# A change to a kernel

A Trainium2 kernel in raw Bass. Each change is traced through the code before it is run; then its result is given, and at the end why.

## The inputs

The reference program's inputs, by name, type and shape:

~~~text
L0_attn_x: float32 [8, 512, 128]
L0_attn_Wq: float32 [128, 128]
L0_attn_Wk: float32 [128, 128]
L0_attn_Wv: float32 [128, 1024]
L0_attn_Wo: float32 [1024, 128]
L0_ffn_w_gate: float32 [128, 8]
L0_ffn_c_fc: float32 [8, 128, 384]
L0_ffn_c_proj: float32 [8, 192, 128]
L1_attn_Wq: float32 [128, 128]
L1_attn_Wk: float32 [128, 128]
L1_attn_Wv: float32 [128, 128]
L1_attn_Wb: float32 [4, 128]
L1_attn_Wdec: float32 [4, 128]
L1_attn_Wmix: float32 [4, 128]
L1_attn_mix_bias: float32 [4]
L1_attn_wq_conv: float32 [128, 4]
L1_attn_wk_conv: float32 [128, 4]
L1_attn_wv_conv: float32 [128, 4]
L1_attn_onorm_w: float32 [32]
L1_attn_Wo: float32 [128, 128]
L1_ffn_wqkv: float32 [2, 128, 1536]
L1_ffn_q_scale: float32 [2, 64]
L1_ffn_k_scale: float32 [2, 64]
L1_ffn_wo: float32 [2, 512, 128]
L1_ffn_ln_g: float32 [2, 128]
L1_ffn_ln_b: float32 [2, 128]
L1_ffn_w1: float32 [2, 128, 682]
L1_ffn_b1: float32 [2, 682]
L1_ffn_w2: float32 [2, 341, 128]
L1_ffn_b2: float32 [2, 128]
~~~

## The kernel

This version passes the check below. Parts that the changes do not touch are left out, as marked.

~~~python
from contextlib import ExitStack
import numpy as np
import concourse.bass as bass
from concourse import mybir
F32 = mybir.dt.float32
BF16 = mybir.dt.bfloat16
U32 = mybir.dt.uint32
ALU = mybir.AluOpType
ACT = mybir.ActivationFunctionType
AX_X = mybir.AxisListType.X
P = 128
B, T = 8, 512
NT = T // P
NTILE = B * NT
BANK = 512
# ... lines 16 to 24 left out
NCH = T // CH
SUB = 16
SUB_SLICES = (SUB + 1) // 3
DEPTH, H2, D2, WIN = 2, 8, 64, 64
G2 = H2 // 2
HH = H2 // 2
KX = P + WIN
QK = 2 * H2 * D2
HID = int(P * 4 * 2 / 3)
HCH = [(0, 128), (128, 128), (256, HID - 256)]
AREA_B = 17152
# ... lines 36 to 42 left out
C_IOTA = C_STRIP + 7 * 64
C_SEL = C_IOTA + 8
# ... lines 45 to 48 left out
def constants():
# ... lines 50 to 58 left out
    for half in range(2):
# ... lines 60 to 74 left out
    half = np.arange(0, D2, 2, dtype=np.float32)
    inv = (np.float32(1.0) / np.float32(10000.0) ** (half / np.float32(D2))).astype(np.float32)
# ... lines 77 to 81 left out
    cos, sin = np.cos(freqs), np.sin(freqs)
# ... lines 83 to 87 left out
def layer_norm_steps(nc, s, dve, x_tile, stats, moments, var_eps, rstd, out, tiles=NT, done=0):
    for t in range(tiles):
        nc.vector.bn_stats(stats[:, 6 * t:6 * t + 6], x_tile(t)).then_inc(s["stats"], 1)
    for t in range(tiles):
        dve.wait_ge(s["stats"], done * tiles + t + 1)
# ... lines 93 to 99 left out
def split_steps(nc, dve, s, rest, part, parts, view, half):
    for n in range(3):
# ... lines 102 to 104 left out
        nc.vector.tensor_copy(part, rest).then_inc(s["shift_part"], 1)
        dve.wait_ge(s["shift_part"], 3 * half + n + 1)
        nc.vector.tensor_copy(parts(n), view).then_inc(s["shift_parts"], 1)
        if n < 2:
            nc.vector.tensor_tensor(rest, rest, part, ALU.subtract).then_inc(s["shift_rest"], 1)
# ... lines 110 to 115 left out
def network(nc, ins, out):
    (x_in, w_q0, w_k0, w_v0, w_o0, w_gate, c_fc, c_proj, w_q1, w_k1, w_v1, w_beta, w_decay, w_mix, mix_bias,
     conv_q, conv_k, conv_v, onorm, w_o1, w_qkv, scales, w_oa, ln_g, ln_b, w_1, b_1, w_2, b_2, const_in) = ins
    with ExitStack() as ctx:
        def sb(name, cols, dt=F32, rows=P):
            return ctx.enter_context(nc.sbuf_tensor(name, [rows, cols], dt))
# ... lines 122 to 125 left out
        PS = ctx.enter_context(nc.psum_tensor("PS", [P, 8 * BANK], F32))
        def bank(k, a=0, b=BANK):
            return PS[:, BANK * k + a:BANK * k + b]
# ... lines 129 to 134 left out
        shift_d = nc.dram_tensor("shift_d", (2, 6, G0 // 2, T), BF16, kind="Internal").ap()
        cst = sb("cst", C_LOOP)
        ident = cst[:, C_ID:C_ID + P]
# ... lines 138 to 144 stand in the diff
        wo0 = sb("wo0", H0 * DV0)
        route_w = sb("route_w", 2 * NTILE)
        slot_from = sb("slot_from", 2 * NTILE, U32)
# ... lines 148 to 156 left out
        w1_sb = sb("w1_sb", DEPTH * 2 * HID)
        w2_sb = sb("w2_sb", DEPTH * 3 * P)
        b1_sb = sb("b1_sb", DEPTH * 6)
# ... lines 160 to 166 stand in the diff
        def taker(area, cols):
            at = [0]
            def take(n, dt=F32):
                n = n if dt != BF16 else n // 2
                at[0] += n
                if at[0] > cols:
                    raise ValueError("the area is too small")
                part = area[:, at[0] - n:at[0]]
                return part if dt == F32 else part.bitcast(dt)
            return take
        take = taker(area_b, AREA_B)
        hT = take(T)
        hs = take(T)
        s1 = take(T)
        v2 = take(NT * H2 * D2)
# ... lines 182 to 187 stand in the diff
        xnT_a = sb("xnT_a", T)
        stats_a = sb("stats_a", 6 * NT)
        moments_a = sb("moments_a", 2 * NT)
        var_eps_a = sb("var_eps_a", NT)
        rstd_a = sb("rstd_a", NT)
        squares2 = work_b[:, 0:QK]
# ... lines 194 to 213 stand in the diff
        rstd_b = sb("rstd_b", NT)
        N8 = NTILE * NE
        take = taker(area_b, AREA_B)
# ... lines 217 to 243 left out
        take = taker(area_b[:, AT_ROUTING:AREA_B], AREA_B - AT_ROUTING)
# ... lines 245 to 248 left out
        take = taker(xn_all, NTILE * P)
# ... lines 250 to 254 left out
        take = taker(work_a, 17920)
# ... lines 256 to 284 left out
        take = taker(work_a, 17920)
# ... lines 286 to 292 left out
        low = take(3 * T)
# ... lines 294 to 310 left out
        A_NAMES = ("xT x from_b weight_b v v_act v_dve stacked scores max sum log "
                   "shift_rest shift_part shift_parts shiftT shiftT_copied shift_out shifted scoresT probs context ctxT "
                   "attn picked moe_half moe silu_moe gated x1").split()
        D_NAMES = ("stats moments variance rstd normed transposed T_copied qkv conv silu gates sigmoid squares sumsq root "
                   "inverse qk_n scaled ema_in ema rowsT rows_act kk low flipped low_out tri_in tri_zero sub_term sub_added tri_out "
# ... lines 316 to 323 stand in the diff
            raise ValueError("too few semaphores")
        sa = dict(zip(A_NAMES, pool))
        sd = dict(zip(D_NAMES, pool[len(A_NAMES):]))
        sb_ = dict(zip(B_NAMES, pool[len(A_NAMES) + len(D_NAMES):]))
        A_COUNTS = dict(xT=16, x=16, from_b=1, weight_b=1, v=2 * NT, v_act=NT, v_dve=NT, stacked=64, scores=3 * G0, max=4 * G0,
                        sum=8 * G0, log=2, shift_rest=6, shift_part=6, shift_parts=6, shiftT=2, shiftT_copied=2,
                        shift_out=32, shifted=64, scoresT=3 * G0, probs=3 * G0, context=3 * G0, ctxT=G0, attn=1, picked=1,
                        moe_half=2 * NT - 1, moe=NT, silu_moe=1, gated=1, x1=1)
        D_COUNTS = dict(stats=NT, moments=NT, variance=1, rstd=1, normed=NT, transposed=NT, T_copied=1, qkv=3, conv=12,
                        silu=3, gates=3, sigmoid=4, squares=2, sumsq=2, root=2, inverse=2, qk_n=2, scaled=2, ema_in=1,
                        ema=1, rowsT=3 * NT, rows_act=3, kk=2, low=8, flipped=3, low_out=32, tri_in=32, tri_zero=2,
# ... lines 335 to 337 left out
        PER_BATCH = dict(o_sq=1, o_ms=1, o_log=1, o_inverse=1, o_final=1, s1_mm=1, s1=1, yT=NT, shift_low=1, shift_high=2,
                         silu=1, product=1, final=1, hT_rows=1, hT_zero=1)
# ... lines 340 to 347 stand in the diff
                           zeros=1, cleared=16 * 9, presets=2, preset=64, scaled=2, converted=1, ready=1,
                           stats=NTILE, moments=NTILE, variance=B, rstd=B, normed=NTILE, transposed=B, T_copied=B,
# ... lines 350 to 357 left out
        if len(HEAD_COUNTS) > len(later) + len(spare):
            raise ValueError("too few semaphores for the head")
# ... lines 360 to 370 left out
        def maxes_done(m):
            return 4 * (m // 3) + (1, 3, 4)[m % 3]
# ... lines 373 to 378 stand in the diff
        def g32(ap):
            return ap.rearrange("p (n j) -> p n j", j=CH)
        def chunks(in_place=False):
            for t in range(NT):
                for a in range(16):
                    h, c = divmod(a, 4) if in_place else (a % 4, a // 4)
# ... lines 385 to 395 left out
        def half_rows(e):
            return slice(64 * e, 64 * e + 64)
        def limits(half, e, to, first, blocks, repeats=1):
            rows = strip16[half_rows(e), 64 * first:64 * (first + blocks)]
            if repeats > 1:
                rows = rows.unsqueeze(1).to_broadcast([64, repeats, 64 * blocks])
            return nc.tensor.matmul(to, pick16[half_rows(e), half * P:(half + 1) * P], rows, start=False, stop=True,
                                    tile_position=(64 * e, 0), skip_group_check=True)
        def attention_pe(pe, b):
# ... lines 405 to 419 left out
            def shifts_T(half, k):
                pe.wait_ge(sa["shift_parts"], ofa("shift_parts", 3 * half + 3))
                for i in range(NT):
                    a = (half * NT + i) * 3 * G0
                    last = nc.tensor.transpose(PS[0:3 * G0, k * BANK + i * P:k * BANK + (i + 1) * P],
                                               shift_parts0[:, a:a + 3 * G0], ident)
                last.then_inc(sa["shiftT"], 1)
            for m in range(UNITS):
# ... lines 428 to 439 left out
                for i in QTILES[u]:
                    n = (i + 1) * P
                    for e in range(2):
                        a = base + BANK * e + Q_AT[i]
                        nc.tensor.matmul(PS[:, a:a + n], qS[half_rows(e), g * T + i * P:g * T + (i + 1) * P],
                                         kS[half_rows(e), g * T:g * T + n], start=(i != 0), stop=False,
                                         tile_position=(64 * e, 0), skip_group_check=True)
# ... lines 447 to 449 left out
                for e in range(2):
                    to = bank(2 * (m % 2) + e, a, a + n * P)
                    if n > 1:
                        to = to.rearrange("p (n c) -> p n c", c=P)[:, :, 64:P]
                    else:
                        to = to[:, 64:P]
# ... lines 456 to 458 left out
            for m in range(UNITS + 1):
# ... lines 460 to 463 left out
                if m < UNITS:
# ... lines 465 to 472 left out
                    for j in KTILES[u]:
                        n = T - j * P
                        for e in range(2):
                            a = BANK * e + K_AT[j]
                            nc.tensor.matmul(PS[:, a:a + n], kS[half_rows(e), g * T + j * P:g * T + (j + 1) * P],
                                             qS[half_rows(e), g * T + j * P:(g + 1) * T], start=(j != 3), stop=False,
                                             tile_position=(64 * e, 0), skip_group_check=True)
                    n = len(KTILES[u])
                    for half in range(2):
                        for e in range(2):
                            if n > 1:
                                to = bank(e).rearrange("p (n c) -> p n c", c=P)[:, 0:3 * n - 2:3, :]
                                to = to if half else to[:, :, 0:64]
                            else:
                                to = bank(e, 0, (64, P)[half])
                            last = limits(half, e, to, (2, 1)[half], (1, 2)[half], n)
                    last.then_inc(sa["scoresT"], 1)
                if m:
# ... lines 491 to 499 left out
                    for j in KTILES[u]:
                        n = T - j * P
                        for e in range(2):
                            r, h = 64 * e, 2 * g + e
                            a = 1024 * ((m - 1) % 3) + (512, 512, 256)[u] * e + K_AT[j]
                            last = nc.tensor.matmul(PS[r:r + DV0, (2 + g % 2) * BANK + j * P:(3 + g % 2) * BANK],
                                                    v0[:, (j * H0 + h) * DV0:(j * H0 + h + 1) * DV0],
                                                    probsT[:, a:a + n], start=(j == 0), stop=(j == 2),
                                                    tile_position=(0, r), skip_group_check=True)
# ... lines 509 to 519 left out
        def delta_pe(pe, b):
# ... lines 521 to 582 left out
            for rc, blk, _, _, _ in chunks(in_place=True):
                last = nc.tensor.matmul(PS[rc, blk:blk + CH], level[rc, blk:blk + CH],
                                        inv_t[rc, blk:blk + CH], start=True, stop=True,
                                        tile_position=(rc.start, rc.start))
# ... lines 587 to 616 left out
            for x in range(2):
                pe.wait_ge(sd["step"], ofd("step", 2 * x + 2))
                pe.wait_ge(sd["n_kept"], ofd("n_kept", 2 * x + 2))
                for rc, blk, rh, tok, feat in chunks():
                    c = rc.start // 32
                    if c // 2 == x:
                        for n in range(2):
                            o = BANK * c + 256 + n * P + tok // P * CH
                            last = nc.tensor.matmul(PS[rh, o:o + CH], uw[rc, 2 * blk + n * CH:2 * blk + (n + 1) * CH],
                                                    low[rc, 2 * T + blk:2 * T + blk + CH],
                                                    start=(n == 0 and tok < P), stop=True,
                                                    tile_position=(rc.start, rh.start), skip_group_check=True)
                last.then_inc(sd["pu_mm"], 1)
            yield
            def read(n):
                t, c = divmod(n, 4)
                for h in range(H1):
                    rh = slice(32 * h, 32 * h + 32)
                    o = BANK * c + 256 + P + t * CH
                    last = nc.tensor.matmul(PS[rh, o:o + CH], state[rh, n * CH:(n + 1) * CH],
                                            read_out[rh, n * CH:(n + 1) * CH], start=False, stop=True,
                                            tile_position=(rh.start, rh.start), skip_group_check=True)
                return last
            late = [n for n in range(4, NCH) if n % 4 == 0 or n > 8 and n % 4 == 1]
            pe.wait_ge(sd["stepT"], ofd("stepT", 1))
            for n in range(1, NCH):
                pe.wait_ge(sd["state"], ofd("state", n))
                if n < NCH - 1:
                    for h in range(H1):
                        rh = slice(32 * h, 32 * h + 32)
                        last = nc.tensor.matmul(PS[rh, state_at(n)], stepT[rh, n * CH:(n + 1) * CH],
                                                state[rh, n * CH:(n + 1) * CH], start=False, stop=True,
                                                tile_position=(rh.start, rh.start), skip_group_check=True)
# ... lines 650 to 666 left out
            def shift_logs(half):
                at = slice(half * NT * G0, (half + 1) * NT * G0)
                act.wait_ge(sa["sum"], ofa("sum", (half + 1) * NT * G0))
                nc.scalar.activation(log_sums0[:, at], sums0[:, at], ACT.Ln).then_inc(sa["log"], 1)
            def shifts_copied(half, k):
                act.wait_ge(sa["shiftT"], ofa("shiftT", half + 1))
                nc.scalar.copy(shiftT0[0:3 * G0, half * T:(half + 1) * T], PS[0:3 * G0, k * BANK:(k + 1) * BANK]
                               ).then_inc(sa["shiftT_copied"], 1)
# ... lines 675 to 787 left out
            def shifts(half):
                at = slice(half * NT * G0, (half + 1) * NT * G0)
                to = shift_parts0[:, half * NT * 3 * G0:(half + 1) * NT * 3 * G0].rearrange(
                    "p (i e r g) -> p i r g e", e=2, r=3, g=G0 // 2)
                dve.wait_ge(sa["log"], ofa("log", half + 1))
                nc.vector.scalar_tensor_tensor(shift_rest0[:, at].rearrange("p (i h) -> p h i", h=G0),
                                               log_sums0[:, at].rearrange("p (h i) -> p h i", i=NT), -1.0,
                                               neg_max0[:, at].rearrange("p (h i) -> p h i", i=NT),
                                               ALU.mult, ALU.add).then_inc(sa["shift_rest"], 1)
                split_steps(nc, dve, sa, shift_rest0[:, at], shift_part0[:, at],
                            lambda n: to[:, :, n], shift_part0[:, at].rearrange("p (i g e) -> p i g e", i=NT, e=2), 2 * b + half)
# ... lines 799 to 824 left out
                    nc.vector.tensor_copy(ctx0T[:, g * T:(g + 1) * T], bank(2 + g % 2)).then_inc(sa["ctxT"], 1)
# ... lines 826 to 838 left out
        def delta_dve(dve, b):
# ... lines 840 to 931 left out
            for n in range(1, NCH):
                at = slice(n * CH, (n + 1) * CH)
# ... lines 934 to 1090 left out
        def local_pe(pe, b, l):
            s, past, once = sb_, counted(PER_LAYER, b * DEPTH + l, HEAD_ENDS), counted(PER_BATCH, b, HEAD_ENDS)
            y, out1 = ys[b % 2], out1s[b % 2]
            def fill(n):
                if b == B - 1:
                    for _ in range(n):
                        nc.tensor.matmul(bank(0), pick16[:, 0:P], strip16[:, 0:P].unsqueeze(1).to_broadcast([P, NT, P]),
                                         start=True, stop=True)
# ... lines 1099 to 1129 left out
            for t in range(NT + 1):
                if t < NT:
# ... lines 1132 to 1139 left out
                    for n in range(3):
                        if n < 2 and t:
                            pe.wait_ge(s["normed_qk"], past("normed_qk", 2 * (t - 1) + n + 1))
                        if n == 2 and t:
                            pe.wait_ge(s["v_copied"], past("v_copied", t))
                        if n == 2 and t >= 2:
                            pe.wait_ge(s["turned_k"], past("turned_k", t - 1))
# ... lines 1147 to 1154 left out
                        last = nc.tensor.matmul(bank(7, c * P, (c + 1) * P), out1[:, c * P:(c + 1) * P], wo1[:, :],
                                                start=True, stop=True)
                    last.then_inc(s["s1_mm"], 1)
# ... lines 1158 to 1169 stand in the diff
            for m in range(8):
                g, x = divmod(m, 2)
                if m >= 2:
                    fill(3)
                    pe.wait_ge(s["sum"], past("sum", 4 * (m - 1)))
                for i in (2 * x, 2 * x + 1):
                    n = Q2_KEYS[i]
                    for e in range(2):
                        a = (4 + 2 * x + e) * BANK + Q2_AT[i]
                        nc.tensor.matmul(PS[:, a:a + n], q2[half_rows(e), g * T + i * P:g * T + (i + 1) * P],
                                         k2[half_rows(e), g * T + (i + 1) * P - n:g * T + (i + 1) * P],
                                         start=(i % 2 == 0), stop=False, tile_position=(64 * e, 0),
                                         skip_group_check=True)
                for half in range(2):
                    for e in range(2):
                        to = bank(4 + 2 * x + e, 0, W2Q[x])
                        if x == 0:
                            last = limits(half, e, to, (0, 2)[half], 5)
                        else:
                            last = limits(half, e, to.rearrange("p (n c) -> p n c", c=KX), (2, 4)[half], 3, 2)
                last.then_inc(s["scores"], 1)
                yield
            for m in range(9):
# ... lines 1193 to 1241 stand in the diff
                            r = 64 * e
# ... lines 1243 to 1249 stand in the diff
                yield
            pe.wait_ge(s["ctxT"], past("ctxT", 4))
            for t in range(NT):
                for c in range(4):
                    k = l * 512 + c * P
                    last = nc.tensor.matmul(bank(4, t * P, (t + 1) * P), ctx2T[:, c * T + t * P:c * T + (t + 1) * P],
                                            w_oa_sb[:, k:k + P], start=(c == 0), stop=(c == 3))
            last.then_inc(s["wo"], 1)
            yield
            pe.wait_ge(s["y_new"], past("y_new", 1))
            upper = y[:, :].rearrange("p (t r d) -> p t r d", r=2, d=64)[:, :, 1, :]
            nc.tensor.matmul(bank(6, 0, 256), cst[:, C_STEP:C_STEP + P], upper, start=True, stop=True)
            nc.tensor.matmul(bank(6, 64, 256), cst[:, C_CORNER:C_CORNER + P], upper[:, 0:3, :],
                             start=False, stop=True, skip_group_check=True).then_inc(s["step_mm"], 1)
# ... lines 1264 to 1286 left out
            for c, (start, n) in enumerate(HCH):
# ... lines 1288 to 1291 left out
                for t in range(NT):
                    o = bank(6, t * P, (t + 1) * P)
                    k = (l * 3 + c) * P
                    last = nc.tensor.matmul(o, glu[0:n, c * T + t * P:c * T + (t + 1) * P],
                                            w2_sb[0:n, k:k + P], start=(c == 0 and t == 0), stop=True,
                                            skip_group_check=True)
            last.then_inc(s["w2_mm"], 1)
            yield
        def local_act(act, b, l):
# ... lines 1301 to 1321 left out
            for t in range(NT + 1):
                if t < NT:
# ... lines 1324 to 1334 left out
                    nc.scalar.copy(v2[:, t * 512:(t + 1) * 512], bank(6)).then_inc(s["v_copied"], 1)
                    yield
                if t < NT:
                    for n in range(2):
                        at = slice((2 * t + n) * H2, (2 * t + n + 1) * H2)
                        act.wait_ge(s["clip"], past("clip", 2 * t + n + 1))
                        nc.scalar.activation(inv2[:, at], sumsq2[:, at], ACT.Ln).then_inc(s["log_ss"], 1)
                        act.wait_ge(s["log_ss"], past("log_ss", 2 * t + n + 1))
                        nc.scalar.activation(inv2[:, at], inv2[:, at], ACT.Exp, scale=-0.5).then_inc(s["inverse"], 1)
                if t == 0 and l == 0:
                    act.wait_ge(s["s1_mm"], once("s1_mm", 1))
                    nc.scalar.copy(s1[:, :], bank(7)).then_inc(s["s1"], 1)
                if t:
                    act.wait_ge(s["turn_q"], past("turn_q", t))
                    nc.scalar.copy(q2[:, :].rearrange("p (g c) -> p g c", c=T)[:, :, (t - 1) * P:t * P],
                                   bank(7).rearrange("p (g c) -> p g c", c=P)).then_inc(s["turned_q"], 1)
                    act.wait_ge(s["turn_k"], past("turn_k", t))
# ... lines 1352 to 1397 stand in the diff
            nc.scalar.copy(hs[:, :].rearrange("p (t r d) -> p t r d", r=2, d=64)[:, :, 0, :],
                           y[:, :].rearrange("p (t r d) -> p t r d", r=2, d=64)[:, :, 0, :]).then_inc(s["low"], 1)
# ... lines 1400 to 1417 left out
        def local_dve(dve, b, l):
            s, past, once = sb_, counted(PER_LAYER, b * DEPTH + l, HEAD_ENDS), counted(PER_BATCH, b, HEAD_ENDS)
            x1, y, out1 = x1s[b % 2], ys[b % 2], out1s[b % 2]
            def heads(buf, t):
                return buf[:, (t % 2) * QK:(t % 2 + 1) * QK].rearrange("p (n h d) -> p n h d", n=2, h=H2)
            def table(n, t):
                a = ((l * 4 + n) * NT + t) * D2
                return tables[:, a:a + D2]
            if l == 0:
                if b:
# ... lines 1428 to 1433 stand in the diff
                dve.wait_ge(s["hidden"], past("hidden"))
                nc.vector.memset(hT[64:P, 0:1], 0.0).then_inc(s["shift_high"], 1)
            yield
            def add_rotated(t):
                dve.wait_ge(s["sin"], past("sin", 4 * t + 4))
                dve.wait_ge(s["cos"], past("cos", 2 * (t + 1)))
                k = (t % 2) * QK + 512
                nc.vector.tensor_tensor(rot[:, k:k + 512], rot[:, k:k + 512], rot_sin[:, k:k + 512], ALU.add
                                        ).then_inc(s["rotated"], 1)
            for t in range(NT + 1):
                if t < NT:
                    for n in range(2):
                        at = slice((2 * t + n) * H2, (2 * t + n + 1) * H2)
# ... lines 1447 to 1451 left out
                        nc.vector.tensor_scalar(sumsq2[:, at], sumsq2[:, at], 1e-24, None, ALU.max).then_inc(s["clip"], 1)
# ... lines 1453 to 1455 left out
                    if t >= 2:
                        dve.wait_ge(s["sin"], past("sin", 4 * (t - 1)))
                        dve.wait_ge(s["cos"], past("cos", 2 * (t - 1)))
                        dve.wait_ge(s["turn_k"], past("turn_k", t - 1))
                    for n in range(2):
                        at = slice((2 * t + n) * H2, (2 * t + n + 1) * H2)
                        dve.wait_ge(s["inverse"], past("inverse", 2 * t + n + 1))
                        nc.vector.tensor_tensor(heads(normed2, t)[:, n], bank(4 + n).rearrange("p (h d) -> p h d", d=D2),
                                                inv2[:, at].unsqueeze(2).to_broadcast([P, H2, D2]), ALU.mult
                                                ).then_inc(s["normed_qk"], 1)
                        dve.wait_ge(s["normed_qk"], past("normed_qk", 2 * t + n + 1))
                        nc.vector.tensor_tensor(heads(rot, t)[:, n], heads(normed2, t)[:, n],
                                                table(2 * n, t).unsqueeze(1).to_broadcast([P, H2, D2]), ALU.mult
                                                ).then_inc(s["cos"], 1)
# ... lines 1470 to 1496 stand in the diff
                at = PS[:, (4 + 2 * x) * BANK:(6 + 2 * x) * BANK].rearrange("p (e c) -> p e c", e=2)
                to = neg_max2[:, 2 * g * NT:(2 * g + 2) * NT].rearrange("p (e i) -> p e i", e=2)
                if x == 0:
                    for i in range(2):
                        nc.vector.reduce_max(to[:, :, i], at[:, :, Q2_AT[i]:Q2_AT[i] + Q2_KEYS[i]], AX_X, negate=True
                                             ).then_inc(s["max"], 1)
# ... lines 1503 to 1516 stand in the diff
                    nc.vector.tensor_copy(ctx2T[:, g * T:(g + 1) * T], bank(6 + g % 2)).then_inc(s["ctxT"], 1)
                yield
            dve.wait_ge(s["wo"], past("wo", 1))
            nc.vector.tensor_tensor(y[:, :], y[:, :], bank(4), ALU.add).then_inc(s["y_new"], 1)
            yield
            dve.wait_ge(s["step_mm"], past("step_mm", 1))
            nc.vector.tensor_copy(hs[:, :].rearrange("p (t r d) -> p t r d", r=2, d=64)[:, :, 1, :],
                                  bank(6, 0, 256).rearrange("p (t d) -> p t d", d=64)).then_inc(s["high"], 1)
            dve.wait_ge(s["low"], past("low", 1))
            dve.wait_ge(s["high"], past("high", 1))
# ... lines 1527 to 1540 left out
            nc.vector.tensor_tensor(y[:, :], y[:, :], bank(6), ALU.add).then_inc(s["y_out"], 1)
            if l == DEPTH - 1:
                dve.wait_ge(s["silu"], once("silu", 1))
                nc.vector.tensor_tensor(final, final, s1[:, :], ALU.mult).then_inc(s["product"], 1)
# ... lines 1545 to 1548 left out
        def local_pool(gp, b, l):
# ... lines 1550 to 1557 left out
            for t in range(NT + 1):
# ... lines 1559 to 1562 left out
                if t >= 2:
                    gp.wait_ge(s["rotated"], past("rotated", t - 1))
                    gp.wait_ge(s["rotated_q"], past("rotated_q", t - 1))
                src, to = halves(normed2, t), halves(rot_sin, t)
                for n in range(2):
                    gp.wait_ge(s["normed_qk"], past("normed_qk", 2 * t + n + 1))
                    for r in range(2):
                        nc.gpsimd.tensor_tensor(
                            to[:, n, :, r, :], src[:, n, :, 1 - r, :],
                            table(2 * n + 1, t)[:, 32 * r:32 * r + 32].unsqueeze(1).to_broadcast([P, H2, 32]),
                            ALU.mult).then_inc(s["sin"], 1)
                    if n == 0:
                        gp.wait_ge(s["sin"], past("sin", 4 * t + 2))
                        gp.wait_ge(s["cos"], past("cos", 2 * t + 1))
                        k = (t % 2) * QK
                        nc.gpsimd.tensor_tensor(rot[:, k:k + 512], rot[:, k:k + 512], rot_sin[:, k:k + 512], ALU.add
                                                ).then_inc(s["rotated_q"], 1)
                yield
            for n in range(8 + 9 + 1):
                yield
            gp.wait_ge(s["variance"], past("variance", 1))
            nc.gpsimd.tensor_tensor(rstd_b[:, :], var_eps_b[:, :], minus_half[:, 0:NT], ALU.pow).then_inc(s["rstd"], 1)
            gp.wait_ge(s["low"], past("low", 1))
            gp.wait_ge(s["step_mm"], past("step_mm", 1))
            nc.gpsimd.tensor_tensor(y[:, :].rearrange("p (t f) -> p t f", f=P), y[:, :].rearrange("p (t f) -> p t f", f=P),
                                    b2_sb[:, l * P:(l + 1) * P].unsqueeze(1).to_broadcast([P, NT, P]), ALU.add
# ... lines 1589 to 1622 left out
        def head(c, n):
            return head_c[:, c - C_LOOP:c - C_LOOP + n]
# ... lines 1625 to 1837 left out
        def head_dve(dve):
# ... lines 1839 to 1843 left out
            def stats(b):
# ... lines 1845 to 1929 left out
            nc.vector.tensor_tensor(ranked[:, :], ranked[:, :], bank(7, 0, N8), ALU.add).then_inc(sh["rank"], 1)
            dve.wait_ge(sh["rank"], 2)
            for k in range(2):
                nc.vector.tensor_tensor(prod[:, k * N8:(k + 1) * N8], oh[:, k * N8:(k + 1) * N8], ranked[:, :],
                                        ALU.mult).then_inc(sh["prod"], 1)
# ... lines 1935 to 1939 left out
            nc.vector.scalar_tensor_tensor(slot_f[:, :], choice[:, :], float(CAP), pos[:, :],
                                           ALU.mult, ALU.add).then_inc(sh["slot"], 1)
# ... lines 1942 to 1944 left out
            nc.vector.tensor_tensor(slot_to[:, :], slot_f[:, :], slot_past[:, :], ALU.add).then_inc(sh["slot"], 1)
            yield
            nc.vector.tensor_tensor(slot_from[:, :].rearrange("p (t k) -> p t k", k=2),
                                    slot_f[:, :].rearrange("p (k t) -> p t k", k=2),
                                    valid[:, :].rearrange("p (k t) -> p t k", k=2), ALU.mult).then_inc(sh["weight"], 1)
            weight = route_w[:, :].rearrange("p (t k) -> p t k", k=2)
            dve.wait_ge(sh["inverse"], 1)
            nc.vector.tensor_tensor(weight[:, :, 0], wsum[:, :], valid[:, 0:NTILE], ALU.mult).then_inc(sh["weight"], 1)
            nc.vector.tensor_tensor(gap2[:, :], gap2[:, :], wsum[:, :], ALU.mult).then_inc(sh["weight"], 1)
            dve.wait_ge(sh["weight"], 3)
            nc.vector.tensor_tensor(weight[:, :, 1], gap2[:, :], valid[:, NTILE:2 * NTILE], ALU.mult
                                    ).then_inc(sh["weight"], 1)
# ... lines 1957 to 1965 stand in the diff
                        tables[:, (4 * l + n) * NT * D2:(4 * l + n + 1) * NT * D2].rearrange("p (t d) -> p t d", d=D2),
                        rotary[:, n * NT * D2:(n + 1) * NT * D2].rearrange("p (t d) -> p t d", d=D2),
                        scales_in[:, (4 * l + n) * D2:(4 * l + n + 1) * D2].unsqueeze(1).to_broadcast([P, NT, D2]),
                        ALU.mult)
# ... lines 1970 to 1976 left out
            for e in range(NE):
                for n in range(2):
# ... lines 1979 to 1983 left out
                    nc.vector.tensor_tensor(gated_h[:, a:a + T], silu_h[:, n * T:(n + 1) * T],
                                            PS[0:HC, BANK * k:BANK * (k + 1)], ALU.mult).then_inc(sh["gated"], 1)
# ... lines 1986 to 2141 left out
~~~

## The check

Each version is built for the chip and then run in the instruction-level simulator with its race detector on. The run must end, and the outputs must be finite and agree with the reference within bounds. A version can fail by a data race, a semaphore race, a deadlock, NaN or inf, wrong values, a read of memory that it has not written, or a refusal by the build. The simulator fills memory that was never written with NaN and refuses most reads of bytes that still belong to an earlier tile.

## Change 1, to the kernel above

~~~diff
--- before.py
+++ after.py
@@ -138,7 +138,6 @@
         ones_row = cst[0:1, C_ONES:C_ONES + P]
         pick16 = sb("pick16", 2 * P, BF16)
         strip16 = sb("strip16", 7 * 64, BF16)
-        select16 = sb("select16", HH * P, BF16)
         wq0 = sb("wq0", P)
         wk0 = sb("wk0", P)
         wv0 = sb("wv0", H0 * DV0)
@@ -160,7 +159,6 @@
         b2_sb = sb("b2_sb", DEPTH * P)
         ln_sb = sb("ln_sb", 2 * DEPTH)
         tables = sb("tables", DEPTH * 4 * NT * D2)
-        shift_parts2 = sb("shift_parts2", 2 * NT * P)
         eps = sb("eps", 2)
         minus_half = sb("minus_half", 2 * H2)
         area_b = sb("area_b", AREA_B)
@@ -182,6 +180,9 @@
         q2 = take(G2 * T)
         k2 = take(G2 * T)
         work_b = take(7 * QK)
+        zero64 = take(64)
+        PROBS_AT = 3 * T + NT * H2 * D2 + 2 * G2 * T
+        ZERO_AT = PROBS_AT + 7 * QK
         x1s = [sb("x1_even", T), take(T)]
         ys = [sb("y_even", T), take(T)]
         out1s = [sb("out1_even", T), take(T)]
@@ -194,20 +195,16 @@
         normed2 = work_b[:, QK:3 * QK]
         rot = work_b[:, 3 * QK:5 * QK]
         rot_sin = work_b[:, 5 * QK:7 * QK]
-        probs2 = work_b[:, 0:2 * 768]
-        dump2 = work_b[:, 2 * QK:3 * QK]
-        ctx2T = rot
+        probs2T = q2[:, 0:2 * 768]
+        ctx2T = k2
         glu = work_b[:, 0:3 * T]
         gelu = work_b[:, 5 * QK:6 * QK]
         final = v2[:, 0:T]
-        shiftT2 = sb("shiftT2", 2 * T, BF16)
         sumsq2 = sb("sumsq2", NT * 2 * H2)
         inv2 = sb("inv2", NT * 2 * H2)
         neg_max2 = sb("neg_max2", H2 * NT)
         sums2 = sb("sums2", H2 * NT)
-        log_sums2 = sb("log_sums2", H2 * NT)
-        shift_rest2 = sb("shift_rest2", NT * H2)
-        shift_part2 = sb("shift_part2", NT * H2, BF16)
+        inv_sums2 = sb("inv_sums2", H2 * NT)
         stats_b = sb("stats_b", 6 * NT)
         moments_b = sb("moments_b", 2 * NT)
         var_eps_b = sb("var_eps_b", NT)
@@ -316,8 +313,8 @@
                    "inv_in level product product_copied updated "
                    "added uw_mm uw_act uw_dve mn_mm step n_kept stepT pu_mm read_out state_mm state out_mm diff mixed").split()
         B_NAMES = ("o_sq o_ms o_log o_inverse o_final s1_mm s1 yT shift_low shift_high qk_mm v sq v_copied ss clip log_ss inverse "
-                   "normed_qk cos sin rotated rotated_q turn_q turn_k turned_q turned_k scores max sum log shift_rest "
-                   "shift_part shift_parts shiftT shiftT_copied scoresT probs context ctxT wo y_new step_mm low high "
+                   "normed_qk cos sin rotated rotated_q turn_q turn_k turned_q turned_k scores max sum inv_sum "
+                   "shared flipped probs context ctxT wo y_new step_mm low high "
                    "stats moments variance rstd normed h_mm h_ready hidden gelu glu w2_mm y_out silu product final "
                    "stored hT_rows hT_zero biased").split()
         if len(A_NAMES) + len(D_NAMES) + len(B_NAMES) > len(pool):
@@ -340,8 +337,7 @@
         PER_LAYER = dict(qk_mm=2 * NT, v=NT, sq=2 * NT, v_copied=NT, ss=2 * NT, clip=2 * NT, log_ss=2 * NT, inverse=2 * NT,
                          normed_qk=2 * NT, cos=2 * NT, sin=4 * NT,
                          rotated=NT, rotated_q=NT, turn_q=NT, turn_k=NT, turned_q=NT, turned_k=NT, scores=8, max=12,
-                         sum=32, log=2, shift_rest=6, shift_part=6, shift_parts=6, shiftT=2, shiftT_copied=2,
-                         scoresT=8, probs=8, context=8, ctxT=4, wo=1, y_new=1, step_mm=1, low=1, high=1, stats=NT,
+                         sum=32, inv_sum=8, shared=32, flipped=8, probs=8, context=8, ctxT=4, wo=1, y_new=1, step_mm=1, low=1, high=1, stats=NT,
                          moments=NT, variance=1, rstd=1, normed=NT, h_mm=1, h_ready=1, hidden=6, gelu=3, glu=3,
                          w2_mm=1, y_out=1, biased=1)
         HEAD_COUNTS = dict(kept=1, x_in_0=16, x_in_1=16, x_in_2=16, x_in_3=16, loaded_first=16 * 5, loaded=16 * 43,
@@ -373,6 +369,14 @@
         Q2_AT, Q2_KEYS = (0, P, 0, KX), (P, KX, KX, KX)
         K2_AT, K2_QUERIES = (0, KX, 0, KX), (KX, KX, KX, P)
         W2Q, W2K = (320, 384), (384, 320)
+        def probs_of(h, i):
+            a = h * 704 + (0, 128, 320, 512)[i]
+            return work_b[:, a:a + Q2_KEYS[i]]
+        def own_keys_of(h, i):
+            return probs_of(h, i)[:, Q2_KEYS[i] - P:]
+        def late_keys_of(h, i):
+            a = h * 704 + (0, 128, 320, 512)[i]
+            return bass.AP(area_b, PROBS_AT + a, [[AREA_B, P], [ZERO_AT - PROBS_AT - a, 2], [1, 64]])
         def mask(n, groups=NCH):
             a = C_DELTA + n * CH
             return cst[:, a:a + CH].unsqueeze(1).to_broadcast([P, groups, CH])
@@ -1158,12 +1162,6 @@
                 if t:
                     turn(t - 1)
                 yield
-            def shifts_T(half, k):
-                pe.wait_ge(s["shift_parts"], past("shift_parts", 3 * half + 3))
-                for i in range(NT):
-                    a = (half * NT + i) * P
-                    last = nc.tensor.transpose(bank(k, i * P, (i + 1) * P), shift_parts2[:, a:a + P], ident)
-                last.then_inc(s["shiftT"], 1)
             pe.wait_ge(s["turned_q"], past("turned_q", NT))
             pe.wait_ge(s["turned_k"], past("turned_k", NT))
             pe.wait_ge(s["normed_qk"], past("normed_qk", 2 * NT))
@@ -1193,49 +1191,30 @@
                 g, x = divmod(m, 2)
                 if m < 8:
                     if m == 0:
-                        fill(4)
+                        fill(7)
                         pe.wait_ge(s["sum"], past("sum", 28))
-                        shifts_T(0, 4)
-                        fill(3)
-                        pe.wait_ge(s["shiftT_copied"], past("shiftT_copied", 1))
                     else:
                         pe.wait_ge(s["probs"], past("probs", m))
-                    if m == 4:
-                        pe.wait_ge(s["shiftT_copied"], past("shiftT_copied", 2))
-                    half = g // 2
-                    for j in (2 * x, 2 * x + 1):
-                        n = K2_QUERIES[j]
-                        for e in range(2):
-                            h = 2 * g + e
+                    pe.wait_ge(s["shared"], past("shared", 8 * g + 8))
+                    for e in range(2):
+                        for j in (2 * x, 2 * x + 1):
                             a = (4 + e) * BANK + K2_AT[j]
-                            nc.tensor.matmul(PS[:, a:a + n], select16[half_rows(e), (h % HH) * P:(h % HH + 1) * P],
-                                             shiftT2[half_rows(e), half * T + j * P:half * T + j * P + n],
-                                             start=(j % 2 == 0), stop=False, tile_position=(64 * e, 0),
-                                             skip_group_check=True)
-                        for e in range(2):
+                            if j + 1 < NT:
+                                nc.tensor.transpose(PS[:, a + P:a + 2 * P], late_keys_of(2 * g + e, j + 1), ident)
+                            if j % 2:
+                                nc.tensor.transpose(PS[:, a:a + P], own_keys_of(2 * g + e, j), ident)
+                        for j in (2 * x, 2 * x + 1):
                             a = (4 + e) * BANK + K2_AT[j]
-                            nc.tensor.matmul(PS[:, a:a + n], k2[half_rows(e), g * T + j * P:g * T + (j + 1) * P],
-                                             q2[half_rows(e), g * T + j * P:g * T + j * P + n], start=False, stop=False,
-                                             tile_position=(64 * e, 0), skip_group_check=True)
-                    for late in range(2):
-                        for e in range(2):
-                            to = bank(4 + e, 0, W2K[x])
-                            if x:
-                                last = limits(late, e, to, (2, 1)[late], 5)
-                            else:
-                                last = limits(late, e, to.rearrange("p (n c) -> p n c", c=KX), (2, 4)[late], 3, 2)
-                    last.then_inc(s["scoresT"], 1)
+                            if j % 2 == 0:
+                                last = nc.tensor.transpose(PS[:, a:a + P], own_keys_of(2 * g + e, j), ident)
+                    last.then_inc(s["flipped"], 1)
                 if m == 1:
                     pe.wait_ge(s["sum"], past("sum", 32))
-                    shifts_T(1, 7)
                 if m:
                     g, x = divmod(m - 1, 2)
                     pe.wait_ge(s["probs"], past("probs", m))
-                    if x == 0:
-                        if g == 1:
-                            pe.wait_ge(s["shiftT_copied"], past("shiftT_copied", 2))
-                        if g >= 2:
-                            pe.wait_ge(s["ctxT"], past("ctxT", g - 1))
+                    if x == 0 and g >= 2:
+                        pe.wait_ge(s["ctxT"], past("ctxT", g - 1))
                     for j in (2 * x, 2 * x + 1):
                         n = K2_QUERIES[j]
                         for e in range(2):
@@ -1243,7 +1222,7 @@
                             a = 768 * ((m - 1) % 2) + W2K[x] * e + K2_AT[j]
                             v = (j * H2 + 2 * g + e) * D2
                             o = (6 + g % 2) * BANK + j * P
-                            last = nc.tensor.matmul(PS[r:r + D2, o:o + n], v2[:, v:v + D2], probs2[:, a:a + n],
+                            last = nc.tensor.matmul(PS[r:r + D2, o:o + n], v2[:, v:v + D2], probs2T[:, a:a + n],
                                                     start=(j == 0), stop=(j == NT - 1), tile_position=(0, r),
                                                     skip_group_check=True)
                     last.then_inc(s["context"], 1)
@@ -1352,46 +1331,27 @@
                     nc.scalar.copy(k2[:, :].rearrange("p (g c) -> p g c", c=T)[:, :, (t - 1) * P:t * P],
                                    bank(6).rearrange("p (g c) -> p g c", c=P)).then_inc(s["turned_k"], 1)
                 yield
-            def shift_logs(half):
-                at = slice(half * NT * HH, (half + 1) * NT * HH)
-                act.wait_ge(s["sum"], past("sum", NT * HH * (half + 1)))
-                nc.scalar.activation(log_sums2[:, at], sums2[:, at], ACT.Ln).then_inc(s["log"], 1)
-            def shifts_copied(half, k):
-                act.wait_ge(s["shiftT"], past("shiftT", half + 1))
-                nc.scalar.copy(shiftT2[:, half * T:(half + 1) * T], bank(k)).then_inc(s["shiftT_copied"], 1)
-            n = 0
             for m in range(8):
                 g, x = divmod(m, 2)
-                if m == 7:
-                    shifts_copied(0, 4)
                 act.wait_ge(s["max"], past("max", 3 * g + (2, 3)[x]))
                 for i in (2 * x, 2 * x + 1):
                     for e in range(2):
                         k = (2 * g + e) * NT + i
                         a, w = (4 + 2 * x + e) * BANK + Q2_AT[i], Q2_KEYS[i]
-                        if n >= 4:
-                            act.wait_ge(s["sum"], past("sum", n - 3))
-                        nc.scalar.activation(dump2[:, n % 4 * 256:n % 4 * 256 + w], PS[:, a:a + w], ACT.Exp,
+                        nc.scalar.activation(probs_of(2 * g + e, i), PS[:, a:a + w], ACT.Exp,
                                              bias=neg_max2[:, k:k + 1], accum_out=sums2[:, k:k + 1]
                                              ).then_inc(s["sum"], 1)
-                        n += 1
-                if m == 3:
-                    shift_logs(0)
-                if m == 7:
-                    shift_logs(1)
                 yield
             for m in range(9):
                 if m < 8:
                     x = m % 2
-                    act.wait_ge(s["scoresT"], past("scoresT", m + 1))
+                    act.wait_ge(s["flipped"], past("flipped", m + 1))
                     if m >= 2:
                         act.wait_ge(s["context"], past("context", m - 1))
                     a = 768 * (m % 2)
-                    nc.scalar.activation(probs2[:, a:a + 2 * W2K[x]].rearrange("p (e c) -> p e c", e=2),
-                                         PS[:, 4 * BANK:6 * BANK].rearrange("p (e c) -> p e c", e=2)[:, :, 0:W2K[x]],
-                                         ACT.Exp).then_inc(s["probs"], 1)
-                if m == 1:
-                    shifts_copied(1, 7)
+                    nc.scalar.copy(probs2T[:, a:a + 2 * W2K[x]].rearrange("p (e c) -> p e c", e=2),
+                                   PS[:, 4 * BANK:6 * BANK].rearrange("p (e c) -> p e c", e=2)[:, :, 0:W2K[x]]
+                                   ).then_inc(s["probs"], 1)
                 yield
             yield
             act.wait_ge(s["y_new"], past("y_new", 1))
@@ -1428,6 +1388,8 @@
                     dve.wait_ge(s["hidden"], past("hidden"))
                 nc.vector.memset(hT[64:P, 0:1], 0.0).then_inc(s["hT_zero"], 1)
                 dve.wait_ge(s["o_inverse"], once("o_inverse", 1))
+                if b == 0:
+                    nc.vector.memset(zero64, 0.0)
                 nc.vector.scalar_tensor_tensor(out1[:, :], out1[:, :], column[:, 1:2], hs[:, :], ALU.mult, ALU.mult
                                                ).then_inc(s["o_final"], 1)
             else:
@@ -1470,27 +1432,18 @@
                 else:
                     add_rotated(NT - 1)
                 yield
-            def shifts(half):
-                at = slice(half * NT * HH, (half + 1) * NT * HH)
-                to = shift_parts2[:, half * NT * P:(half + 1) * NT * P].rearrange("p (i e c) -> p i e c", e=2, c=64)
-                dve.wait_ge(s["log"], past("log", half + 1))
-                nc.vector.scalar_tensor_tensor(
-                    shift_rest2[:, at].rearrange("p (i h) -> p h i", h=HH),
-                    log_sums2[:, at].rearrange("p (h i) -> p h i", i=NT), -1.0,
-                    neg_max2[:, at].rearrange("p (h i) -> p h i", i=NT),
-                    ALU.mult, ALU.add).then_inc(s["shift_rest"], 1)
-                rest_, part = shift_rest2[:, at], shift_part2[:, at]
-                for n in range(3):
-                    dve.wait_ge(s["shift_rest"], past("shift_rest", 3 * half + n + 1))
-                    if n:
-                        dve.wait_ge(s["shift_parts"], past("shift_parts", 3 * half + n))
-                    nc.vector.tensor_copy(part, rest_).then_inc(s["shift_part"], 1)
-                    dve.wait_ge(s["shift_part"], past("shift_part", 3 * half + n + 1))
-                    nc.vector.tensor_copy(to[:, :, :, n * HH:(n + 1) * HH],
-                                          part.rearrange("p (i h) -> p i h", h=HH).unsqueeze(2).to_broadcast(
-                                              [P, NT, 2, HH])).then_inc(s["shift_parts"], 1)
-                    if n < 2:
-                        nc.vector.tensor_tensor(rest_, rest_, part, ALU.subtract).then_inc(s["shift_rest"], 1)
+            def shared_out(m):
+                g, x = divmod(m, 2)
+                sums, inv = (buf[:, 2 * g * NT:(2 * g + 2) * NT].rearrange("p (e i) -> p e i", e=2)[:, :, 2 * x:2 * x + 2]
+                             for buf in (sums2, inv_sums2))
+                dve.wait_ge(s["sum"], past("sum", 4 * m + 4))
+                nc.vector.reciprocal(inv, sums).then_inc(s["inv_sum"], 1)
+                dve.wait_ge(s["inv_sum"], past("inv_sum", m + 1))
+                for i in (2 * x, 2 * x + 1):
+                    for e in range(2):
+                        k = (2 * g + e) * NT + i
+                        nc.vector.tensor_scalar(probs_of(2 * g + e, i), probs_of(2 * g + e, i), inv_sums2[:, k:k + 1], None,
+                                                ALU.mult).then_inc(s["shared"], 1)
             for m in range(8):
                 g, x = divmod(m, 2)
                 dve.wait_ge(s["scores"], past("scores", m + 1))
@@ -1503,14 +1456,13 @@
                 else:
                     nc.vector.reduce_max(to[:, :, 2:4], at[:, :, 0:2 * KX].rearrange("p e (i k) -> p e i k", k=KX), AX_X,
                                          negate=True).then_inc(s["max"], 1)
-                if m == 4:
-                    dve.wait_ge(s["max"], past("max", 6))
-                    shifts(0)
+                if m >= 2:
+                    shared_out(m - 2)
                 yield
             for m in range(9):
                 if m == 0:
-                    dve.wait_ge(s["max"], past("max", 12))
-                    shifts(1)
+                    shared_out(6)
+                    shared_out(7)
                 if m and m % 2 == 0:
                     g = m // 2 - 1
                     dve.wait_ge(s["context"], past("context", m))
@@ -1957,9 +1909,6 @@
             dve.wait_ge(sh["loaded"], 16 * len(LOADS))
             nc.vector.tensor_copy(w_gates[:, :].rearrange("p (g d) -> p g d", d=DH1),
                                   gates_in[:, :].unsqueeze(2).to_broadcast([P, 3 * H1, DH1]))
-            nc.vector.tensor_copy(select16[:, :].rearrange("p (h d) -> p h d", d=P),
-                                  head(C_SEL, HH).unsqueeze(2).to_broadcast([P, HH, P]))
-            nc.vector.memset(shift_parts2[:, :], 0.0)
             for l in range(DEPTH):
                 for n in range(4):
                     last = nc.vector.tensor_tensor(
~~~

### Trace

Step 1. The diff, in order.
- select16 and shift_parts2 go.
- zero64 is taken from area_b after work_b. PROBS_AT and ZERO_AT are new, and the odd x1/y/out1 tiles move by 64 columns.
- probs2T lies on q2 and ctx2T on k2. probs2, dump2 and the shift buffers go, and inv_sums2 is new.
- Semaphores: inv_sum (8), shared (32) and flipped (8) replace the log, shift and scoresT names.
- probs_of and own_keys_of are views over work_b. late_keys_of is a hand-built pattern over area_b.
- PE: the second pass of score matmuls becomes transposes into banks 4 and 5. Context matmuls read probs2T.
- ACT: Exp writes probs_of. A copy moves banks 4 and 5 into probs2T.
- DVE: memset of zero64, shared_out in place of shifts, and two initialisations leave the head.

Step 2. Space and offsets. 3·512 + 2048 + 2048 + 2048 = 7680, which equals PROBS_AT (1536 + 2048 + 4096). work_b has 7·1024 = 7168 columns, so ZERO_AT = 14848, exactly where zero64 begins. Adding 64 and 3·512 gives 16448, below AREA_B = 17152. The taker accepts it.

Step 3. Does probs_of stay inside work_b? One head takes 128+192+192+192 = 704 columns. Head 7 ends at 8·704 = 5632, below 7168. The range covers squares2, normed2, rot and the first 512 columns of rot_sin. ACT's first Exp waits on "max", DVE's max on "scores", and PE's scores on turned_q, turned_k and normed_qk at their full counts. turned_q and turned_k follow PE's transposes of rot. The waits inside turn() are left out, but those transposes need the finished rot, so the Pool and DVE reads of rot_sin precede them. No open access shows here.

Step 4. Semaphore trips, layer 0.
- ACT m=0 waits max 2 and gives sum 4; m=1 waits max 3 and gives sum 8; m=7 gives 32.
- DVE m=2 waits scores 3, does its max, then shared_out(0) waits sum 4, gives inv_sum 1, waits for it, and gives shared 4.
- DVE m=7 runs shared_out(5), which waits sum 24. shared_out(6) and shared_out(7) wait for 28 and 32, ending with inv_sum 8 and shared 32.
- PE scores m=2 waits sum 4, which needs only ACT's m=0. No cycle.
- PE second loop: m=0 and 1 wait shared 8, m=2 waits 16, m=6 waits 32. These are exactly the tiles of heads 2g and 2g+1 in units 2g and 2g+1.
The counts agree with the table.

Step 5. PSUM banks. At m=0 PE waits sum 28, so Exp of unit 6 has left banks 4 and 5. Unit 7 uses banks 6 and 7, and the first context write into bank 6 at m=1 follows sum 32. Later flips wait probs m, so ACT's copy has left banks 4 and 5. Context for g=1 goes to bank 7, already free after sum 32; g≥2 waits ctxT. DVE's shared_out touches only SBUF. No two engines meet in one bank.

Step 6. probs2T on q2, ctx2T on k2. PE reads q2 and k2 last in scores unit 7. ACT's first write to probs2T waits flipped 1, a PE increment later in program order; the Trainium skill's TensorE page says MATMULs complete in that order. Reusing slot 768·(m%2) waits context m-1, which covers the matmuls that read unit m-2. DVE writes ctx2T after context 2. Both overlays are ordered.

Step 7. zero64's memset carries no increment. It stands on DVE before o_final, and PE reaches zero64 only after "shared", from far later DVE instructions on the same FIFO queue. It is written before the first read. Which head tiles lie at those columns is left out, so nothing is claimed about them.

Step 8. Transpose destinations, x=0, bank 4, K2_AT = 0 and 192. j=0: late keys of tile 1 go to 128:256. j=1: late keys of tile 2 go to 320:448, then own keys of tile 1 to 192:320, replacing the surplus columns 192:256. Last, own keys of tile 0 go to 0:128. ACT copies 0:384. For x=1, j=2's late part goes to 128:256, j=3's own to 192:320, j=2's own to 0:128, and 320 columns are copied. Every copied column is written, with the query columns in the right places. The partitions remain to be checked.

Step 9. Which partition does each late key get? For i=1 the scores use k2 columns (i+1)·P-192 onward, that is keys 64..255. So probs_of(h,1)[:, 0:64] holds keys 64..127 of key tile 0. The context matmul contracts partition p of probs2T with partition p of v2 tile j, token j·P+p. These probabilities therefore belong on partitions 64..127, with zeros on 0..63.

Step 10. What does late_keys_of give? Its pattern is `bass.AP(area_b, PROBS_AT + a, [[AREA_B, P], [ZERO_AT - PROBS_AT - a, 2], [1, 64]])`. For h=0, i=1: a=128, start 7808, step 7040. Block 0 is columns 7808..7871, the late probabilities; block 1 is 14848..14911, the zeros. Element order becomes output partition order: partitions 0..63 receive the probabilities of keys 64..127, and 64..127 receive zero. That is the reverse of Step 9. The step stays in one partition row and in bounds, so nothing needs to refuse it.

Step 11. Could those entries be masked, making the swap harmless? The removed transposed masks, on x=0, gave key half 0 strip blocks 2,3,4 and half 1 blocks 4,5,6 over queries early, late, next early. On x=1 half 1 takes blocks 1,2,3 for key tile 2. A causal window of 64 fits only if blocks 1 and 4 are fully masked and 3 and 6 are the open triangle for late keys against next-early queries. The forward limits for x=1 give early queries block 2, an open triangle, over the previous late keys. These weights are real, and the removed matmul `k2[..., j * P:(j + 1) * P]` put them on partitions 64..127. The swap is not harmless.

Step 12. Consequence. For queries 128..191, the weight of key 64+r multiplies v of token r. The same holds for tiles 2 and 3, every head, layer and batch. Query 128 has 64 of its 65 keys in the late block, so its context is largely made of wrong rows. Values stay finite.

Step 13. Remaining places. reciprocal reads sums of at least about 1, since the maximum is subtracted. tensor_scalar takes a [P,1] fp32 scalar from SBUF and works in place. Transposes are fp32 with an fp32 ident into PSUM, and ACT reads PSUM and writes SBUF. All are legal. The removed waits leave no remaining wait on a dropped name in the printed lines.

Step 14. Weighing. Ordering, banks, space and counts hold in the printed lines. The reversed block order in late_keys_of is met on every schedule and changes attention for half the queries of three tiles. The forecast is a run that ends with finite outputs that differ from the reference.

Verdict before the run: it gives wrong values (chance of passing: 4 in 100).

### Result

The version was refused by the build.

~~~text
AssertionError: matmul: the stationary operand (lhsT) lowers to [[17152, 128], [7040, 2], [1, 64]], which must be a [K, M] pattern with exactly one free dimension (got 3 dims including the partition dim); slice or rearrange lhsT so its free dims merge (the compiler back end: "RHS AP can only have one free dimension")
  line 2035, in _: woven(slices("tensor"), {"H": head_pe(pe), "A": stream_a(attention_pe, delta_pe, pe), "B": stream_b(local_pe, pe)})
  line 112, in woven: next(streams[name], None)
  line 1978, in stream_b: yield from local(handle, b, l)
  line 1203, in local_pe: nc.tensor.transpose(PS[:, a + P:a + 2 * P], late_keys_of(2 * g + e, j + 1), ident)
~~~

## Trying a fix

The message rejects a stationary operand that lowers to [[17152, 128], [7040, 2], [1, 64]]: 17152 is AREA_B, 7040 is the step of Step 10 for head 0, tile 1 (14848 - 7680 - 128). Two blocks 7040 columns apart cannot merge into one free dimension, so `late_keys_of`, added by the change, can never be the `lhsT` of `nc.tensor.transpose`. Step 10 called this pattern legal; its other finding, that the blocks are in reversed order, holds as well and would have come next. Swapping the blocks leaves two free dimensions. A repair can put the late keys' probabilities on partitions 64..127 and zeros on 0..63, each from an operand of one free dimension. Two identity matmuls of 64 output partitions do both. Placing zeros beside every tile in work_b would need clearing in every layer. `own_keys_of` is a plain slice and needs nothing.

~~~diff
--- before.py
+++ after.py
@@ -182,6 +182,4 @@
         work_b = take(7 * QK)
         zero64 = take(64)
-        PROBS_AT = 3 * T + NT * H2 * D2 + 2 * G2 * T
-        ZERO_AT = PROBS_AT + 7 * QK
         x1s = [sb("x1_even", T), take(T)]
         ys = [sb("y_even", T), take(T)]
@@ -376,6 +374,5 @@
             return probs_of(h, i)[:, Q2_KEYS[i] - P:]
         def late_keys_of(h, i):
-            a = h * 704 + (0, 128, 320, 512)[i]
-            return bass.AP(area_b, PROBS_AT + a, [[AREA_B, P], [ZERO_AT - PROBS_AT - a, 2], [1, 64]])
+            return probs_of(h, i)[:, 0:64]
         def mask(n, groups=NCH):
             a = C_DELTA + n * CH
@@ -1201,5 +1198,7 @@
                             a = (4 + e) * BANK + K2_AT[j]
                             if j + 1 < NT:
-                                nc.tensor.transpose(PS[:, a + P:a + 2 * P], late_keys_of(2 * g + e, j + 1), ident)
+                                for r, part in ((0, zero64), (64, late_keys_of(2 * g + e, j + 1))):
+                                    nc.tensor.matmul(PS[r:r + 64, a + P:a + 2 * P], part, ident,
+                                                     start=True, stop=True, tile_position=(0, r))
                             if j % 2:
                                 nc.tensor.transpose(PS[:, a:a + P], own_keys_of(2 * g + e, j), ident)
~~~

Each stationary operand is now 64 adjacent columns, and its output tile (0, 0) or (0, 64) has the form that the context matmuls already use. The late keys meet the v2 rows of their own tokens. Order, banks and counts stay as they were, and no space is added. What remains is a fault the refusal hid: a left-out head tile on the columns of zero64 or work_b, or a left-out reader of a removed name. The printed waits make success likely. Chance of passing: 77 in 100.

The patched version passed the check.

The run confirms that the patched operands are accepted and that nothing else in the change fails this check; it was not run on a chip. The patch cures the fault for the check. It gives up one transpose per late tile for two identity matmuls. "would have come next" is not shown: the reversed order was never run alone, as one patch mended both faults. No other printed place needs mending.

## Why change 1 failed

The builder takes the data of a transpose as a matmul's stationary operand, and that operand must have exactly one free dimension; the rule comes from the refusal itself. The SBUF page of the Trainium skill allows several step and count pairs in an operand, so the narrower rule does not follow from it. Before the change these matmuls had plain slices of `select16` and `k2` as stationary operands, and the transposes took `shift_parts2[:, a:a + P]`.

On a chip. The build refuses this version, so no program exists and nothing reaches a chip.

The trace in hindsight. Step 10 went wrong in "nothing needs to refuse it", and Step 13 repeated it with "All are legal". Step 10 checked only bounds and partition row, and Step 13 only dtypes and memories. Neither counted the free dimensions of the stationary operand. Step 14 built on both when it forecast a run that ends with finite outputs; there was no run.

Step 7 closed the memset of `zero64` on queue order. The patched version keeps that memset without an increment of its own and passes, so the ordering through "shared" was enough for the check.

Steps 9 to 12 name a second fault, the reversed order of late keys and zeros. The printed arithmetic supports it, and no run shows it alone. The patched version does not have it: row offset 64 receives the late keys and row offset 0 the zeros.

To carry over. When a change feeds a new access pattern, hand-built or made by slicing and rearranging, to a transpose or as a matmul's lhsT, write out its step and count pairs and check that the free ones merge into a single dimension, before tracing what the values mean.
